# A change to a kernel

A Trainium2 kernel in Tile for eight cores. Each change is traced through the code before it is run; then its result is given, and at the end why.

## The inputs

From the reference program:

~~~python
kernel_name = 'mk_flamingo_gated_d1_seqx_r8_c3ecbb'
~~~

The reference program's inputs, by name, type and shape, before any split over the cores:

~~~text
x: bfloat16 [16, 256, 128]
ctx_512: bfloat16 [16, 64, 64]
g_xattn: bfloat16 [1]
g_ffn: bfloat16 [1]
L0_xattn_Wk: bfloat16 [128, 128]
L0_xattn_bk: bfloat16 [128]
L0_xattn_Wq: bfloat16 [128, 128]
L0_xattn_bq: bfloat16 [128]
L0_xattn_Wv: bfloat16 [128, 128]
L0_xattn_bv: bfloat16 [128]
L0_xattn_Wck: bfloat16 [64, 128]
L0_xattn_bck: bfloat16 [128]
L0_xattn_Wcq: bfloat16 [128, 128]
L0_xattn_bcq: bfloat16 [128]
L0_xattn_Wcv: bfloat16 [64, 128]
L0_xattn_bcv: bfloat16 [128]
L0_xattn_Wp: bfloat16 [128, 128]
L0_xattn_bp: bfloat16 [128]
L0_ffn_gate_w: bfloat16 [16, 128]
L0_ffn_w1: bfloat16 [16, 64, 128]
L0_ffn_w3: bfloat16 [16, 64, 128]
L0_ffn_w2: bfloat16 [16, 128, 64]
L0_ffn_sw1: bfloat16 [64, 128]
L0_ffn_sw3: bfloat16 [64, 128]
L0_ffn_sw2: bfloat16 [128, 64]
~~~

## The kernel

This version passes the check below.

~~~python
from contextlib import ExitStack
from concourse import mybir
from concourse.libnrt import CoreAddress
from concourse.replica_groups import get_dma_mask_from_physical, logical_to_physical_core_id
BF = mybir.dt.bfloat16
F32 = mybir.dt.float32
AF = mybir.ActivationFunctionType
OP = mybir.AluOpType
AX = mybir.AxisListType
ET = mybir.EngineType
SCALE = float(1.0 / 8.0 ** 0.5)
UNITS = [(0, 0), (0, 1), (1, 1), (1, 0)]
def input_shard_spec():
    eight = ("core_a", "core_b", "hbm")
    return {"x": (eight, None, None), "ctx_512": (eight, None, None)}
def kernel(tc, ins, outs):
    nc = tc.nc
    out = outs[0]
    X = {k.replace("L0_xattn_", "").replace("L0_ffn_", ""): v for k, v in ins.items()}
    with ExitStack() as es:
        cst = es.enter_context(tc.sbuf_pool(name="cst", bufs=1))
        wrk = es.enter_context(tc.sbuf_pool(name="wrk", bufs=2))
        pS = es.enter_context(tc.psum_pool(name="pS", bufs=2))
        pB = es.enter_context(tc.psum_pool(name="pB", bufs=1))
        def ct(shape, dt, name):
            return cst.tile(shape, dt, name=name, tag=name)
        def spair(dt=F32, n=512):
            return pS.tile([128, 2, n], dt, name="S", tag="S")
        def bank(dt=F32, n=512):
            return pB.tile([128, n], dt, name="bk", tag="bk", bufs=2)
        xp = ct([128, 2, 2, 128], BF, "xp")
        xv = X["x"][:, :, :].rearrange("b (w p) c -> p b w c", w=2)
        W = {n: ct([64 if n in ("Wck", "Wcv") else 128, 128], BF, "t" + n)
             for n in ("Wq", "Wk", "Wv", "Wcq", "Wck", "Wcv", "Wp")}
        ctxn = ct([128, 64], BF, "ctxn")
        bcol = ct([128, 4], BF, "bcol")
        gcol = ct([128, 2], BF, "gcol")
        bprow = ct([1, 128], BF, "bprow")
        gn = ct([16, 128], BF, "gn")
        w1n = ct([128, 9, 128], BF, "w1n")
        w3n = ct([128, 9, 128], BF, "w3n")
        w2n = ct([128, 17, 64], BF, "w2n")
        def ldw(q, n):
            q.dma_start(out=W[n][:], in_=X[n][:, :])
        nc.sync.dma_start(out=xp[:, 0], in_=xv[:, 0])
        ldw(nc.scalar, "Wk")
        nc.sync.dma_start(out=ctxn[:], in_=X["ctx_512"][:, :, :].flatten_outer_dims())
        ldw(nc.scalar, "Wq")
        nc.scalar.preload_act_table_set("natural_log_exp_and_others")
        ldw(nc.sync, "Wck")
        ldw(nc.sync, "Wcq")
        nc.sync.dma_start(out=xp[:, 1], in_=xv[:, 1])
        ldw(nc.sync, "Wv")
        ldw(nc.sync, "Wcv")
        nc.sync.dma_start(out=w3n[:, 0:8, :], in_=X["w3"][:, :, :].rearrange("e (q g) d -> (e q) g d", g=8))
        ldw(nc.sync, "Wp")
        nc.sync.dma_start(out=bprow[:], in_=X["bp"][:].unsqueeze(0))
        nc.sync.dma_start(out=w3n[0:64, 8, :], in_=X["sw3"][:, :])
        nc.sync.dma_start(out=gn[:], in_=X["gate_w"][:, :])
        nc.sync.dma_start(out=w1n[:, 0:8, :], in_=X["w1"][:, :, :].rearrange("e (q g) d -> (e q) g d", g=8))
        nc.sync.dma_start(out=w1n[0:64, 8, :], in_=X["sw1"][:, :])
        nc.sync.dma_start(out=w2n[:, 0:16, :], in_=X["w2"][:, :, :].rearrange("e d h -> d e h"))
        nc.sync.dma_start(out=w2n[:, 16, :], in_=X["sw2"][:, :])
        ident = ct([128, 128], BF, "ident")
        epst = ct([128, 2], F32, "epst")
        QM = ct([128, 2, 4, 256], BF, "QM")
        QC = ct([128, 2, 4, 256], BF, "QC")
        VB = ct([128, 2, 4, 8, 18], BF, "VB")
        VC = ct([128, 2, 8, 18], BF, "VC")
        tri = ct([128, 64], BF, "tri")
        ones1 = ct([1, 128], BF, "ones1")
        NP = 4
        P = [ct([128, 2, 512], BF, f"P{k}") for k in range(NP)]
        PC = [ct([128, 2, 512], BF, f"PC{k}") for k in range(2)]
        hm = ct([128, 4], F32, "hm")
        w2T = ct([128, 9, 128], BF, "w2T")
        nc.gpsimd.memset(ident[:], 1.0)
        nc.gpsimd.affine_select(out=ident[:], in_=ident[:], pattern=[[1, 128]], compare_op=OP.is_equal,
                                fill=0.0, base=0, channel_multiplier=-1)
        nc.vector.memset(epst[:, 0:1], 1e-5)
        nc.vector.memset(epst[:, 1:2], -0.5)
        nc.vector.memset(QM[:, 0], 0.0)
        nc.vector.memset(QC[:, 0], 0.0)
        nc.vector.reduce_sum(
            out=hm[:], in_=ident[:].rearrange("p (i j d) -> p j i d", j=4, d=8), axis=AX.XY)
        for i, n in ((0, "bq"), (1, "bcq")):
            nc.gpsimd.dma_start(out=bcol[:, i:i + 1], in_=X[n][:].unsqueeze(1))
        nc.gpsimd.memset(tri[:], 1.0)
        for h in range(2):
            nc.gpsimd.affine_select(out=tri[64 * h:64 * h + 64, :], in_=tri[64 * h:64 * h + 64, :], pattern=[[1, 64]],
                                    compare_op=OP.is_ge, fill=0.0, base=0, channel_multiplier=-1)
        nc.gpsimd.memset(VB[:, 0], 0.0)
        nc.gpsimd.memset(VC[:], 0.0)
        for h in range(2):
            sl = slice(64 * h, 64 * h + 64)
            nc.gpsimd.memset(VB[sl, 0, :, :, 9 * h + 8:9 * h + 9], 1.0)
            nc.gpsimd.memset(VC[sl, :, :, 9 * h + 8:9 * h + 9], 1.0)
        for k in range(NP):
            nc.gpsimd.memset(P[k][:, :, 0:64], 0.0)
        def late_consts():
            nc.gpsimd.memset(QM[:, 1], 0.0)
            nc.gpsimd.memset(QC[:, 1], 0.0)
            nc.gpsimd.memset(VB[:, 1], 0.0)
            for h in range(2):
                sl = slice(64 * h, 64 * h + 64)
                nc.gpsimd.memset(VB[sl, 1, :, :, 9 * h + 8:9 * h + 9], 1.0)
            for i, n in ((2, "bv"), (3, "bcv")):
                nc.gpsimd.dma_start(out=bcol[:, i:i + 1], in_=X[n][:].unsqueeze(1))
            nc.gpsimd.dma_start(out=gcol[:, 0:1], in_=X["g_xattn"][:].unsqueeze(0).broadcast_to([128, 1]))
            nc.gpsimd.dma_start(out=gcol[:, 1:2], in_=X["g_ffn"][:].unsqueeze(0).broadcast_to([128, 1]))
            nc.gpsimd.memset(ones1[:], 1.0)
            nc.gpsimd.memset(w1n[64:128, 8, :], 0.0)
            nc.gpsimd.memset(w3n[64:128, 8, :], 0.0)
            nc.gpsimd.memset(w2T[64:128, 8, :], 0.0)
        def stats(mv, w, src, tag):
            st = wrk.tile([128, 6], F32, name="st" + tag, tag="st")
            nc.vector.bn_stats(out=st[:], in_=src)
            nc.vector.bn_aggr(out=mv[:, w, :], in_=st[:])
        def rstd_pool(rs, var):
            nc.gpsimd.tensor_scalar(out=rs, in0=var, scalar1=epst[:, 0:1], scalar2=None, op0=OP.add)
            nc.gpsimd.tensor_tensor(out=rs, in0=rs, in1=epst[:, 1:2].broadcast_to(list(rs.shape)), op=OP.pow)
        def norm(dst, src, mean, rs):
            nc.vector.tensor_scalar(out=dst, in0=src, scalar1=mean, scalar2=rs, op0=OP.subtract, op1=OP.mult)
        xn = ct([128, 2, 2, 128], BF, "xn")
        xnT = ct([128, 2, 256], BF, "xnT")
        ctxT = ct([64, 128], BF, "ctxT")
        kT = ct([128, 2, 256], BF, "kT")
        qT = ct([128, 2, 2, 256], BF, "qT")
        kcT = ct([128, 128], BF, "kcT")
        KP = [ct([128, 2, 4, 2, 64], BF, f"KP{s}") for s in range(2)]
        KC = [ct([128, 2, 2, 64], BF, f"KC{s}") for s in range(2)]
        bcf = ct([128, 4], F32, "bcf")
        mvA = ct([128, 2, 2, 2], F32, "mvA")
        rsA = ct([128, 2, 2], F32, "rsA")
        def ln1_stats(b):
            for w in range(2):
                stats(mvA[:, b], w, xp[:, b, w, :], "a")
        def ln1_norm(b):
            for w in range(2):
                norm(xn[:, b, w, :], xp[:, b, w, :], mvA[:, b, w, 0:1], rsA[:, b, w:w + 1])
        def ln1_T(b):
            t = bank(BF, 1024)
            for w in range(2):
                nc.tensor.transpose(t[:, w * 128:w * 128 + 128], xn[:, b, w, :], ident[:])
            nc.vector.tensor_copy(xnT[:, b, :], t[:, 0:256])
        def kmask(b, s, eng):
            for h in range(2):
                eng.tensor_scalar(out=KP[s][:, b, :, h, :], in0=kT[:, b, :].rearrange("c (m k) -> c m k", k=64),
                                  scalar1=hm[:, 2 * s + h:2 * s + h + 1], scalar2=None, op0=OP.mult)
        def vproj(b):
            t = bank()
            for a in range(2):
                nc.tensor.matmul(t[:, a * 128:a * 128 + 128], lhsT=xnT[:, b, a * 128:a * 128 + 128], rhs=W["Wv"][:],
                                 start=True, stop=True)
            for h in range(2):
                for o in range(2):
                    src = t[64 * o:64 * o + 64, 0:256].rearrange("k (a p e d) -> k a p e d", a=2, e=2, d=8)[:, :, :, h, :]
                    dst = VB[64 * h:64 * h + 64, b].rearrange("k (a o) p e -> k a o p e", o=2)[:, :, o, :, 9 * h:9 * h + 8]
                    nc.vector.tensor_copy(dst, src)
        def vcproj():
            t = bank()
            nc.tensor.matmul(t[:, 0:128], lhsT=ctxT[:], rhs=W["Wcv"][:], start=True, stop=True)
            for h in range(2):
                for b in range(2):
                    src = t[64 * b:64 * b + 64, 0:128].rearrange("k (p e d) -> k p e d", e=2, d=8)[:, :, h, :]
                    nc.vector.tensor_copy(VC[64 * h:64 * h + 64, b, :, 9 * h:9 * h + 8], src)
        def qsplit(dst, src, b, engs):
            for i in range(4):
                rs = slice(32 * i, 32 * i + 32)
                engs[i].tensor_copy(dst[rs, b, i, :], src[rs, :])
        nctr = [0]
        class Item:
            pass
        def mk_item(u, kind, prs):
            it = Item()
            it.u, it.kind, it.prs = u, kind, prs
            return it
        def scores(it):
            b, qt = UNITS[it.u]
            q0 = 128 * qt
            S = it.S = spair()
            if it.kind == "C":
                it.P = PC[b]
                for pr in range(8):
                    i, s = pr // 2, pr % 2
                    nc.tensor.matmul(S[:, pr // 4, (pr % 4) * 128:(pr % 4) * 128 + 128],
                                     lhsT=KC[s][:, b].rearrange("c h k -> c (h k)"),
                                     rhs=QC[:, b, i, q0:q0 + 128], start=True, stop=True)
                nc.scalar.activation(out=it.P[:], in_=S[:], func=AF.Exp, scale=SCALE)
                return
            it.P = P[nctr[0] % NP]
            nctr[0] += 1
            if it.kind == "B":
                blocks = [(0, 64, 1, 64), (64, 128, 0, 0)]
                n = 320
            else:
                blocks = [(0, 64, 3, 192), (64, 128, 2, 128), (192, 128, 1, 128), (320, 128, 0, 128)]
                n = 448
            for x, pr in enumerate(it.prs):
                i, s = pr // 2, pr % 2
                for (c0, w, m, qa) in blocks:
                    nc.tensor.matmul(S[:, x, c0:c0 + w], lhsT=KP[s][:, b, m].rearrange("c h k -> c (h k)"),
                                     rhs=QM[:, b, i, qa:qa + w], start=True, stop=True)
                if it.kind == "B":
                    nc.tensor.matmul(S[:, x, 192:320], lhsT=KC[s][:, b].rearrange("c h k -> c (h k)"),
                                     rhs=QC[:, b, i, q0:q0 + 128], start=True, stop=True)
            nc.scalar.activation(out=it.P[:, :, 64:64 + n], in_=S[:, :, 0:n], func=AF.Exp, scale=SCALE)
        def mask(it, eng):
            if it.kind == "C":
                return
            mv_ = it.P[:, :, 64:192].rearrange("p i (a q) -> p i a q", q=64)
            eng.tensor_tensor(out=mv_, in0=mv_, in1=tri[:].unsqueeze(1).unsqueeze(1).broadcast_to([128, 2, 2, 64]),
                              op=OP.mult)
        Yt = {}
        def pv(it):
            b, qt = UNITS[it.u]
            if it.u not in Yt:
                Yt[it.u] = pB.tile([128, 2, 8, 18], F32, name="Y", tag="Y", bufs=1)
            Y = Yt[it.u]
            Pk = it.P
            if it.kind == "C":
                for pr in range(8):
                    nc.tensor.matmul(Y[:, 1, pr, :], lhsT=Pk[:, pr // 4, (pr % 4) * 128:(pr % 4) * 128 + 128],
                                     rhs=VC[:, b, pr, :], start=True, stop=True)
                return
            ms = [1, 0] if it.kind == "B" else [3, 2, 1, 0]
            for x, pr in enumerate(it.prs):
                for j, m in enumerate(ms):
                    nc.tensor.matmul(Y[:, 0, pr, :], lhsT=Pk[:, x, 128 * j:128 * j + 128], rhs=VB[:, b, m, pr, :],
                                     start=j == 0, stop=j == len(ms) - 1)
                if it.kind == "B":
                    nc.tensor.matmul(Y[:, 1, pr, :], lhsT=Pk[:, x, 256:384], rhs=VC[:, b, pr, :], start=True, stop=True)
        tg = ct([128, 2], F32, "tg")
        Wps = ct([128, 128], BF, "Wps")
        brow = ct([1, 128], BF, "brow")
        bvc = ct([128, 1], BF, "bvc")
        w1T = ct([128, 9, 128], BF, "w1T")
        w3T = ct([128, 9, 128], BF, "w3T")
        gT = ct([128, 16], BF, "gT")
        def gates():
            nc.scalar.activation(out=tg[:], in_=gcol[:], func=AF.Exp, scale=2.0)
            nc.vector.tensor_scalar(out=tg[:], in0=tg[:], scalar1=1.0, scalar2=None, op0=OP.add)
            nc.vector.reciprocal(tg[:], tg[:])
            nc.vector.tensor_scalar(out=tg[:], in0=tg[:], scalar1=-2.0, scalar2=1.0, op0=OP.mult, op1=OP.add)
            nc.vector.tensor_scalar(out=Wps[:], in0=W["Wp"][:], scalar1=tg[:, 0:1], scalar2=None, op0=OP.mult)
            nc.vector.tensor_tensor(out=bvc[:], in0=bcol[:, 2:3], in1=bcol[:, 3:4], op=OP.add)
        def bias_row():
            t = bank()
            nc.tensor.matmul(t[0:1, 0:128], lhsT=bvc[:], rhs=Wps[:], start=True, stop=True)
            nc.vector.scalar_tensor_tensor(out=brow[:], in0=bprow[:], scalar=tg[0:1, 0:1], in1=t[0:1, 0:128],
                                           op0=OP.mult, op1=OP.add)
        def wT(src, dst, g0, n):
            t = bank(BF, 1024)
            for g in range(n):
                nc.tensor.transpose(t[:, g * 128:g * 128 + 128], src[:, g0 + g, :], ident[:])
            nc.vector.tensor_copy(dst[:, g0:g0 + n, :].rearrange("p g c -> p (g c)"), t[:, 0:n * 128])
        def gTprep():
            t = bank(BF, 1024)
            nc.tensor.transpose(t[:, 0:16], gn[:], ident[0:16, 0:16])
            nc.vector.tensor_copy(gT[:], t[:, 0:16])
        def w2prep(part):
            t = bank(BF, 1024)
            if part < 2:
                w2v = w2n[:, 0:16, :].rearrange("d e (q g) -> d g e q", g=8)
                for g in range(4):
                    nc.tensor.transpose(t[:, g * 128:g * 128 + 128], w2v[:, 4 * part + g, :, :], ident[:])
                nc.vector.tensor_scalar(out=w2T[:, 4 * part:4 * part + 4, :].rearrange("p g c -> p (g c)"),
                                        in0=t[:, 0:512], scalar1=tg[:, 1:2], scalar2=None, op0=OP.mult)
            else:
                nc.tensor.transpose(t[0:64, 0:128], w2n[:, 16, :], ident[:])
                nc.vector.tensor_scalar(out=w2T[0:64, 8, :], in0=t[0:64, 0:128], scalar1=tg[0:64, 1:2], scalar2=None,
                                        op0=OP.mult)
        x1 = pB.tile([128, 4, 128], F32, name="x1", tag="x1", bufs=1)
        res = ct([128, 4, 128], BF, "res")
        def chain(u, last):
            b, qt = UNITS[u]
            Y = Yt[u]
            rc = wrk.tile([128, 2, 16], F32, name="rc", tag="rc")
            yn = wrk.tile([128, 2, 128], BF, name="yn", tag="yn")
            yv = Y[:].rearrange("p s a (e d) -> p s (a e) d", d=9)
            nc.vector.reciprocal(rc[:], yv[:, :, :, 8])
            nc.vector.tensor_tensor(out=yn[:].rearrange("p s (h d) -> p s h d", d=8), in0=yv[:, :, :, 0:8],
                                    in1=rc[:].unsqueeze(3).broadcast_to([128, 2, 16, 8]), op=OP.mult)
            xo = x1[:, u, :]
            nc.tensor.matmul(xo, lhsT=ident[:], rhs=xp[:, b, qt, :], start=u == 0, stop=False, skip_group_check=True)
            nc.tensor.matmul(xo, lhsT=ones1[:], rhs=brow[:], start=False, stop=False, skip_group_check=True)
            yield
            t = bank()
            for s in range(2):
                nc.tensor.matmul(t[:, 0:128], lhsT=yn[:, s, :], rhs=ident[:], start=s == 0, stop=s == 1)
            yT = wrk.tile([128, 128], BF, name="yT", tag="yT")
            nc.vector.tensor_copy(yT[:], t[:, 0:128])
            yield
            nc.tensor.matmul(xo, lhsT=yT[:], rhs=Wps[:], start=False, stop=False, skip_group_check=True)
            mv = wrk.tile([128, 1, 2], F32, name="mv", tag="mv")
            rs = wrk.tile([128, 1], F32, name="rs", tag="rs")
            stats(mv, 0, xo, "b")
            rstd_pool(rs[:], mv[:, 0, 1:2])
            x2 = wrk.tile([128, 128], BF, name="x2", tag="x2")
            norm(x2[:], xo, mv[:, 0, 0:1], rs[:])
            yield
            t = bank(BF, 1024)
            nc.tensor.transpose(t[:, 0:128], x2[:], ident[:])
            x2T = ct([128, 128], BF, f"x2T{u}")
            nc.vector.tensor_copy(x2T[:], t[:, 0:128])
            yield
            lg = bank()
            nc.tensor.matmul(lg[:, 0:16], lhsT=x2T[:], rhs=gT[:], start=True, stop=True)
            m8 = wrk.tile([128, 8], F32, name="m8", tag="m8")
            sh = wrk.tile([128, 16], F32, name="sh", tag="sh")
            ex = wrk.tile([128, 16], F32, name="ex", tag="ex")
            th = wrk.tile([128, 16], F32, name="th", tag="th")
            sm = wrk.tile([128, 1], F32, name="sm", tag="sm")
            nc.vector.max(out=m8[:], in_=lg[:, 0:16])
            nc.vector.tensor_scalar(out=sh[:], in0=lg[:, 0:16], scalar1=m8[:, 0:1], scalar2=None, op0=OP.subtract)
            if not last:
                nc.scalar.activation(out=ex[:], in_=sh[:], func=AF.Exp)
            else:
                den = wrk.tile([128, 16], F32, name="den", tag="den")
                nc.scalar.activation(out=ex[:], in_=sh[:], func=AF.Tanh, scale=0.5)
                nc.vector.tensor_scalar(out=den[:], in0=ex[:], scalar1=-1.0, scalar2=1.0, op0=OP.mult, op1=OP.add)
                nc.vector.reciprocal(den[:], den[:])
                nc.vector.scalar_tensor_tensor(out=ex[:], in0=ex[:], scalar=1.0, in1=den[:], op0=OP.add, op1=OP.mult)
            yield
            nc.vector.scalar_tensor_tensor(out=th[:], in0=lg[:, 0:16], scalar=m8[:, 3:4], in1=ex[:], op0=OP.is_ge,
                                           op1=OP.mult, accum_out=sm[:])
            nc.vector.reciprocal(sm[:], sm[:])
            cmb = wrk.tile([128, 16, 8], BF, name="cmb", tag="cmb")
            nc.vector.tensor_scalar(out=cmb[:], in0=th[:].unsqueeze(2).broadcast_to([128, 16, 8]), scalar1=sm[:],
                                    scalar2=None, op0=OP.mult)
            yield
            t = bank()
            nc.tensor.matmul(t[:, 0:128], lhsT=cmb[:].rearrange("p e r -> p (e r)"), rhs=ident[:], start=True, stop=True)
            cB = ct([128, 128], BF, f"cB{u}")
            nc.vector.tensor_copy(cB[:], t[:, 0:128])
            yield
            h3 = [bank(), bank()]
            uu = ct([128, 9, 128], BF, f"uu{u}")
            for k in range(2):
                for g in range(4):
                    nc.tensor.matmul(h3[k][:, g * 128:g * 128 + 128], lhsT=w3T[:, 4 * k + g, :], rhs=x2T[:],
                                     start=True, stop=True)
                nc.vector.tensor_tensor(out=uu[:, 4 * k:4 * k + 4, :], in0=h3[k][:].rearrange("p (g t) -> p g t", g=4),
                                        in1=cB[:].unsqueeze(1).broadcast_to([128, 4, 128]), op=OP.mult)
                if not last:
                    yield
            t = bank()
            nc.tensor.matmul(t[:, 0:128], lhsT=w3T[:, 8, :], rhs=x2T[:], start=True, stop=True)
            nc.vector.tensor_copy(uu[:, 8, :], t[:, 0:128])
            done[u] = (x2T, uu)
            yield
        done = {}
        sil = {}
        def moe_h1(u):
            x2T, uu = done[u]
            S = spair()
            for g in range(8):
                nc.tensor.matmul(S[:, g // 4, (g % 4) * 128:(g % 4) * 128 + 128], lhsT=w1T[:, g, :], rhs=x2T[:],
                                 start=True, stop=True)
            t = bank()
            nc.tensor.matmul(t[:, 0:128], lhsT=w1T[:, 8, :], rhs=x2T[:], start=True, stop=True)
            sl = wrk.tile([128, 9, 128], BF, name="sil", tag="sil")
            nc.scalar.activation(out=sl[:, 0:8, :].rearrange("p (b g) c -> p b (g c)", b=2), in_=S[:], func=AF.Silu)
            nc.scalar.activation(out=sl[:, 8, :], in_=t[:, 0:128], func=AF.Silu)
            sil[u] = sl
        def moe_out(u, eng):
            x2T, uu = done[u]
            act = wrk.tile([128, 9, 128], BF, name="act", tag="act")
            for g0, n in ((0, 4), (4, 5)):
                eng.tensor_tensor(out=act[:, g0:g0 + n, :], in0=uu[:, g0:g0 + n, :], in1=sil[u][:, g0:g0 + n, :],
                                  op=OP.mult)
                for g in range(g0, g0 + n):
                    nc.tensor.matmul(x1[:, u, :], lhsT=act[:, g, :], rhs=w2T[:, g, :], start=False, stop=g == 8,
                                     skip_group_check=True)
            nc.vector.tensor_copy(res[:, u, :], x1[:, u, :])
        ev0 = ct([128, 8, 3, 128], BF, "ev0")
        ev1 = ct([128, 8, 128], BF, "ev1")
        t = bank(BF, 1024)
        nc.tensor.transpose(t[0:64, 0:128], ctxn[:], ident[:])
        ln1_stats(0)
        nc.scalar.activation(out=rsA[:, 0], in_=mvA[:, 0, :, 1], func=AF.Ln, bias=epst[:, 0:1])
        nc.scalar.activation(out=rsA[:, 0], in_=rsA[:, 0], func=AF.Exp, scale=-0.5)
        nc.vector.tensor_copy(ctxT[:], t[0:64, 0:128])
        ln1_norm(0)
        t = bank()
        nc.tensor.matmul(t[:, 0:128], lhsT=W["Wck"][:], rhs=ctxT[:], start=True, stop=True)
        nc.scalar.copy(kcT[:], t[:, 0:128])
        ln1_T(0)
        nc.vector.tensor_copy(bcf[:, 0:2], bcol[:, 0:2])
        for s in range(2):
            for h in range(2):
                nc.gpsimd.tensor_scalar(out=KC[s][:, :, h, :], in0=kcT[:].rearrange("c (b k) -> c b k", k=64),
                                        scalar1=hm[:, 2 * s + h:2 * s + h + 1], scalar2=None, op0=OP.mult)
        t = spair()
        tq = spair()
        nc.tensor.matmul(t[:, 0, 0:256], lhsT=W["Wk"][:], rhs=xnT[:, 0, :], start=True, stop=True)
        nc.tensor.matmul(tq[:, 0, 0:256], lhsT=W["Wq"][:], rhs=xnT[:, 0, :], start=True, stop=True)
        nc.tensor.matmul(tq[:, 1, 0:256], lhsT=W["Wcq"][:], rhs=xnT[:, 0, :], start=True, stop=True)
        nc.vector.tensor_copy(kT[:, 0, :], t[:, 0, 0:256])
        def qev(j, i, eng):
            r = slice(32 * i, 32 * i + 32)
            dst = (QM, QC)[j]
            if eng is nc.scalar:
                nc.scalar.activation(out=dst[r, 0, i, :], in_=tq[r, j, 0:256], func=AF.Identity, bias=bcf[r, j:j + 1])
            else:
                eng.tensor_scalar(out=dst[r, 0, i, :], in0=tq[r, j, 0:256], scalar1=bcf[r, j:j + 1], scalar2=None,
                                  op0=OP.add)
        qev(0, 0, nc.scalar)
        qev(1, 0, nc.scalar)
        kmask(0, 0, nc.vector)
        kmask(0, 1, nc.vector)
        qev(0, 1, nc.scalar)
        qev(1, 1, nc.vector)
        qev(0, 2, nc.vector)
        qev(1, 2, nc.vector)
        qev(0, 3, nc.vector)
        qev(1, 3, nc.vector)
        def proj1():
            t = bank()
            nc.tensor.matmul(t[:, 0:256], lhsT=W["Wk"][:], rhs=xnT[:, 1, :], start=True, stop=True)
            nc.vector.tensor_copy(kT[:, 1, :], t[:, 0:256])
            kmask(1, 0, nc.vector)
            kmask(1, 1, nc.vector)
        def proj1q():
            t = bank()
            for j, n in enumerate(("Wq", "Wcq")):
                nc.tensor.matmul(t[:, j * 256:j * 256 + 256], lhsT=W[n][:], rhs=xnT[:, 1, :], start=True, stop=True)
                nc.vector.tensor_scalar(out=qT[:, 1, j, :], in0=t[:, j * 256:j * 256 + 256], scalar1=bcf[:, j:j + 1],
                                        scalar2=None, op0=OP.add)
            for j, dst in enumerate((QC, QM)):
                qsplit(dst, qT[:, 1, 1 - j, :], 1, [nc.vector] * 4)
        items = []
        for u, (b, qt) in enumerate(UNITS):
            if qt == 0:
                items += [mk_item(u, "B", (2 * k, 2 * k + 1)) for k in range(4)]
            else:
                items += [mk_item(u, "C", ())] + [mk_item(u, "A", (2 * k, 2 * k + 1)) for k in range(4)]
        fill = {
            0: [lambda: vproj(0), vcproj, lambda: ln1_stats(1), lambda: rstd_pool(rsA[:, 1], mvA[:, 1, :, 1]), late_consts],
            1: [lambda: ln1_norm(1)],
            2: [lambda: ln1_T(1)],
            3: [proj1, lambda: vproj(1)],
            4: [gates, proj1q],
            5: [bias_row, lambda: wT(w3n, w3T, 0, 4)],
            6: [gTprep, lambda: wT(w3n, w3T, 4, 5)],
        }
        chains = []
        chain_at = {6: 0, 11: 1, 16: 2}
        later = [lambda: wT(w1n, w1T, 0, 4), lambda: wT(w1n, w1T, 4, 5), lambda: w2prep(0), lambda: w2prep(1),
                 lambda: w2prep(2)]
        with tc.collective(replica_groups=[list(range(8))], shared_outs=[ev0[:], ev1[:]], sems=2) as cc:
            for k, it in enumerate(items):
                scores(it)
                mask(it, nc.gpsimd)
                for f in fill.get(k, []):
                    f()
                for c in chains:
                    next(c, None)
                if k >= 9 and later:
                    later.pop(0)()
                if k >= 2:
                    pv(items[k - 2])
                if k - 2 in (3, 8, 13):
                    c = chain({3: 0, 8: 1, 13: 2}[k - 2], False)
                    next(c)
                    chains.append(c)
            pv(items[-2])
            pv(items[-1])
            for c in chains:
                for _ in c:
                    pass
            for f in later:
                f()
            c3 = chain(3, True)
            next(c3)
            moe_h1(0)
            next(c3)
            next(c3)
            moe_h1(1)
            next(c3)
            moe_out(0, nc.gpsimd)
            next(c3)
            moe_h1(2)
            next(c3)
            moe_out(1, nc.gpsimd)
            next(c3)
            moe_out(2, nc.gpsimd)
            for _ in c3:
                pass
            moe_h1(3)
            ov = out[:, :, :].rearrange("(r b) (w p) c -> p b w r c", b=2, w=2)
            def send(idx):
                src = (res[:, 0:3, :], res[:, 3, :])[idx]
                dst = (ev0, ev1)[idx]
                for arm in tc.SwitchCoreId([ET.Pool, ET.SP]):
                    r = arm.logical % 8
                    base = arm.logical - r
                    ph = [logical_to_physical_core_id(base + k, arm.node_id_4) for k in range(8)]
                    if r != 0:
                        tgt = CoreAddress.from_physical(ph[0])
                        cc.remote_dma(dst[:, r], src, remote_sem=cc.sems[idx],
                                      pid=tgt.pnc, routing_id=tgt.rid,
                                      dma_engine_mask=get_dma_mask_from_physical(ph[r], ph[0]))
                    else:
                        for x, u in enumerate(((0, 1, 2), (3,))[idx]):
                            b, qt = UNITS[u]
                            nc.sync.dma_start(out=ov[:, b, qt, 0], in_=res[:, u, :])
                        if idx == 0:
                            cc.wait_entry_barrier(synchronizes=[ev0[:], ev1[:]])
                        tot = sum(bin(get_dma_mask_from_physical(ph[k], ph[0])).count("1") for k in range(1, 8))
                        cc.wait_inc(cc.sems[idx], tot, acquire=[dst[:]])
                        for x, u in enumerate(((0, 1, 2), (3,))[idx]):
                            b, qt = UNITS[u]
                            src1 = ev0[:, 1:8, x, :] if idx == 0 else ev1[:, 1:8, :]
                            nc.sync.dma_start(out=ov[:, b, qt, 1:8], in_=src1)
            send(0)
            moe_out(3, nc.vector)
            send(1)
~~~

## The check

Each version is built for the chip and then run in the instruction-level simulator with its race detector on. The run must end, and the outputs must be finite and agree with the reference within bounds. A version can fail by a data race, a semaphore race, a deadlock, NaN or inf, wrong values, a read of memory that it has not written, or a refusal by the build. The simulator fills memory that was never written with NaN and refuses most reads of bytes that still belong to an earlier tile. Tile gives a tile its slot at its first write; tiles of one tag take their slots in the order in which the code first writes them, while other ready work may be reordered; a deadlock over slots is found when the kernel is built.

## Change 1, to the kernel above

~~~diff
--- before.py
+++ after.py
@@ -18,6 +18,7 @@
     out = outs[0]
     X = {k.replace("L0_xattn_", "").replace("L0_ffn_", ""): v for k, v in ins.items()}
     with ExitStack() as es:
+        es.enter_context(tc.manual_schedule())
         cst = es.enter_context(tc.sbuf_pool(name="cst", bufs=1))
         wrk = es.enter_context(tc.sbuf_pool(name="wrk", bufs=2))
         pS = es.enter_context(tc.psum_pool(name="pS", bufs=2))
@@ -35,6 +36,7 @@
         ctxn = ct([128, 64], BF, "ctxn")
         bcol = ct([128, 4], BF, "bcol")
         gcol = ct([128, 2], BF, "gcol")
+        brow2 = ct([1, 2, 128], BF, "brow2")
         bprow = ct([1, 128], BF, "bprow")
         gn = ct([16, 128], BF, "gn")
         w1n = ct([128, 9, 128], BF, "w1n")
@@ -45,16 +47,22 @@
         nc.sync.dma_start(out=xp[:, 0], in_=xv[:, 0])
         ldw(nc.scalar, "Wk")
         nc.sync.dma_start(out=ctxn[:], in_=X["ctx_512"][:, :, :].flatten_outer_dims())
-        ldw(nc.scalar, "Wq")
         nc.scalar.preload_act_table_set("natural_log_exp_and_others")
         ldw(nc.sync, "Wck")
+        ldw(nc.sync, "Wq")
+        nc.sync.dma_start(out=brow2[:, 0, :], in_=X["bq"][:].unsqueeze(0))
         ldw(nc.sync, "Wcq")
+        nc.sync.dma_start(out=brow2[:, 1, :], in_=X["bcq"][:].unsqueeze(0))
         nc.sync.dma_start(out=xp[:, 1], in_=xv[:, 1])
         ldw(nc.sync, "Wv")
         ldw(nc.sync, "Wcv")
+        ldw(nc.sync, "Wp")
+        nc.sync.dma_start(out=gcol[:, 0:1], in_=X["g_xattn"][:].unsqueeze(0).broadcast_to([128, 1]))
+        nc.sync.dma_start(out=gcol[:, 1:2], in_=X["g_ffn"][:].unsqueeze(0).broadcast_to([128, 1]))
+        for i, n in ((2, "bv"), (3, "bcv")):
+            nc.sync.dma_start(out=bcol[:, i:i + 1], in_=X[n][:].unsqueeze(1))
+        nc.sync.dma_start(out=bprow[:], in_=X["bp"][:].unsqueeze(0))
         nc.sync.dma_start(out=w3n[:, 0:8, :], in_=X["w3"][:, :, :].rearrange("e (q g) d -> (e q) g d", g=8))
-        ldw(nc.sync, "Wp")
-        nc.sync.dma_start(out=bprow[:], in_=X["bp"][:].unsqueeze(0))
         nc.sync.dma_start(out=w3n[0:64, 8, :], in_=X["sw3"][:, :])
         nc.sync.dma_start(out=gn[:], in_=X["gate_w"][:, :])
         nc.sync.dma_start(out=w1n[:, 0:8, :], in_=X["w1"][:, :, :].rearrange("e (q g) d -> (e q) g d", g=8))
@@ -63,12 +71,11 @@
         nc.sync.dma_start(out=w2n[:, 16, :], in_=X["sw2"][:, :])
         ident = ct([128, 128], BF, "ident")
         epst = ct([128, 2], F32, "epst")
-        QM = ct([128, 2, 4, 256], BF, "QM")
-        QC = ct([128, 2, 4, 256], BF, "QC")
+        QQ = ct([128, 2, 4, 2, 256], BF, "QQ")
         VB = ct([128, 2, 4, 8, 18], BF, "VB")
         VC = ct([128, 2, 8, 18], BF, "VC")
         tri = ct([128, 64], BF, "tri")
-        ones1 = ct([1, 128], BF, "ones1")
+        ones1 = ct([1, 256], BF, "ones1")
         NP = 4
         P = [ct([128, 2, 512], BF, f"P{k}") for k in range(NP)]
         PC = [ct([128, 2, 512], BF, f"PC{k}") for k in range(2)]
@@ -79,45 +86,30 @@
                                 fill=0.0, base=0, channel_multiplier=-1)
         nc.vector.memset(epst[:, 0:1], 1e-5)
         nc.vector.memset(epst[:, 1:2], -0.5)
-        nc.vector.memset(QM[:, 0], 0.0)
-        nc.vector.memset(QC[:, 0], 0.0)
-        nc.vector.reduce_sum(
-            out=hm[:], in_=ident[:].rearrange("p (i j d) -> p j i d", j=4, d=8), axis=AX.XY)
-        for i, n in ((0, "bq"), (1, "bcq")):
-            nc.gpsimd.dma_start(out=bcol[:, i:i + 1], in_=X[n][:].unsqueeze(1))
+        nc.vector.memset(ones1[:], 1.0)
+        nc.vector.memset(QQ[:, 0], 0.0)
+        nc.vector.memset(QQ[:, 1], 0.0)
+        nc.gpsimd.memset(VB[:], 0.0)
+        nc.gpsimd.memset(VC[:], 0.0)
+        for h in range(2):
+            sl = slice(64 * h, 64 * h + 64)
+            nc.gpsimd.memset(VB[sl, :, :, :, 9 * h + 8:9 * h + 9], 1.0)
+            nc.gpsimd.memset(VC[sl, :, :, 9 * h + 8:9 * h + 9], 1.0)
         nc.gpsimd.memset(tri[:], 1.0)
         for h in range(2):
             nc.gpsimd.affine_select(out=tri[64 * h:64 * h + 64, :], in_=tri[64 * h:64 * h + 64, :], pattern=[[1, 64]],
                                     compare_op=OP.is_ge, fill=0.0, base=0, channel_multiplier=-1)
-        nc.gpsimd.memset(VB[:, 0], 0.0)
-        nc.gpsimd.memset(VC[:], 0.0)
-        for h in range(2):
-            sl = slice(64 * h, 64 * h + 64)
-            nc.gpsimd.memset(VB[sl, 0, :, :, 9 * h + 8:9 * h + 9], 1.0)
-            nc.gpsimd.memset(VC[sl, :, :, 9 * h + 8:9 * h + 9], 1.0)
         for k in range(NP):
             nc.gpsimd.memset(P[k][:, :, 0:64], 0.0)
-        def late_consts():
-            nc.gpsimd.memset(QM[:, 1], 0.0)
-            nc.gpsimd.memset(QC[:, 1], 0.0)
-            nc.gpsimd.memset(VB[:, 1], 0.0)
-            for h in range(2):
-                sl = slice(64 * h, 64 * h + 64)
-                nc.gpsimd.memset(VB[sl, 1, :, :, 9 * h + 8:9 * h + 9], 1.0)
-            for i, n in ((2, "bv"), (3, "bcv")):
-                nc.gpsimd.dma_start(out=bcol[:, i:i + 1], in_=X[n][:].unsqueeze(1))
-            nc.gpsimd.dma_start(out=gcol[:, 0:1], in_=X["g_xattn"][:].unsqueeze(0).broadcast_to([128, 1]))
-            nc.gpsimd.dma_start(out=gcol[:, 1:2], in_=X["g_ffn"][:].unsqueeze(0).broadcast_to([128, 1]))
-            nc.gpsimd.memset(ones1[:], 1.0)
-            nc.gpsimd.memset(w1n[64:128, 8, :], 0.0)
-            nc.gpsimd.memset(w3n[64:128, 8, :], 0.0)
-            nc.gpsimd.memset(w2T[64:128, 8, :], 0.0)
+        nc.gpsimd.memset(w1n[64:128, 8, :], 0.0)
+        nc.gpsimd.memset(w3n[64:128, 8, :], 0.0)
+        nc.gpsimd.memset(w2T[64:128, 8, :], 0.0)
         def stats(mv, w, src, tag):
             st = wrk.tile([128, 6], F32, name="st" + tag, tag="st")
             nc.vector.bn_stats(out=st[:], in_=src)
             nc.vector.bn_aggr(out=mv[:, w, :], in_=st[:])
         def rstd_pool(rs, var):
-            nc.gpsimd.tensor_scalar(out=rs, in0=var, scalar1=epst[:, 0:1], scalar2=None, op0=OP.add)
+            nc.vector.tensor_scalar(out=rs, in0=var, scalar1=1e-5, scalar2=None, op0=OP.add)
             nc.gpsimd.tensor_tensor(out=rs, in0=rs, in1=epst[:, 1:2].broadcast_to(list(rs.shape)), op=OP.pow)
         def norm(dst, src, mean, rs):
             nc.vector.tensor_scalar(out=dst, in0=src, scalar1=mean, scalar2=rs, op0=OP.subtract, op1=OP.mult)
@@ -125,11 +117,9 @@
         xnT = ct([128, 2, 256], BF, "xnT")
         ctxT = ct([64, 128], BF, "ctxT")
         kT = ct([128, 2, 256], BF, "kT")
-        qT = ct([128, 2, 2, 256], BF, "qT")
-        kcT = ct([128, 128], BF, "kcT")
+        qT = ct([128, 512], BF, "qT")
         KP = [ct([128, 2, 4, 2, 64], BF, f"KP{s}") for s in range(2)]
         KC = [ct([128, 2, 2, 64], BF, f"KC{s}") for s in range(2)]
-        bcf = ct([128, 4], F32, "bcf")
         mvA = ct([128, 2, 2, 2], F32, "mvA")
         rsA = ct([128, 2, 2], F32, "rsA")
         def ln1_stats(b):
@@ -164,10 +154,16 @@
                 for b in range(2):
                     src = t[64 * b:64 * b + 64, 0:128].rearrange("k (p e d) -> k p e d", e=2, d=8)[:, :, h, :]
                     nc.vector.tensor_copy(VC[64 * h:64 * h + 64, b, :, 9 * h:9 * h + 8], src)
-        def qsplit(dst, src, b, engs):
-            for i in range(4):
-                rs = slice(32 * i, 32 * i + 32)
-                engs[i].tensor_copy(dst[rs, b, i, :], src[rs, :])
+        def qproj(b):
+            t = bank()
+            for j, n in enumerate(("Wq", "Wcq")):
+                o = t[:, 256 * j:256 * j + 256]
+                nc.tensor.matmul(o, lhsT=W[n][:], rhs=xnT[:, b, :], start=True, stop=False)
+                nc.tensor.matmul(o, lhsT=brow2[:, j, :], rhs=ones1[:], start=False, stop=True)
+            return t
+        def qgroup(b, i):
+            r = slice(32 * i, 32 * i + 32)
+            return r, QQ[r, b, i].rearrange("p j q -> p (j q)")
         nctr = [0]
         class Item:
             pass
@@ -185,7 +181,7 @@
                     i, s = pr // 2, pr % 2
                     nc.tensor.matmul(S[:, pr // 4, (pr % 4) * 128:(pr % 4) * 128 + 128],
                                      lhsT=KC[s][:, b].rearrange("c h k -> c (h k)"),
-                                     rhs=QC[:, b, i, q0:q0 + 128], start=True, stop=True)
+                                     rhs=QQ[:, b, i, 1, q0:q0 + 128], start=True, stop=True)
                 nc.scalar.activation(out=it.P[:], in_=S[:], func=AF.Exp, scale=SCALE)
                 return
             it.P = P[nctr[0] % NP]
@@ -200,10 +196,10 @@
                 i, s = pr // 2, pr % 2
                 for (c0, w, m, qa) in blocks:
                     nc.tensor.matmul(S[:, x, c0:c0 + w], lhsT=KP[s][:, b, m].rearrange("c h k -> c (h k)"),
-                                     rhs=QM[:, b, i, qa:qa + w], start=True, stop=True)
+                                     rhs=QQ[:, b, i, 0, qa:qa + w], start=True, stop=True)
                 if it.kind == "B":
                     nc.tensor.matmul(S[:, x, 192:320], lhsT=KC[s][:, b].rearrange("c h k -> c (h k)"),
-                                     rhs=QC[:, b, i, q0:q0 + 128], start=True, stop=True)
+                                     rhs=QQ[:, b, i, 1, q0:q0 + 128], start=True, stop=True)
             nc.scalar.activation(out=it.P[:, :, 64:64 + n], in_=S[:, :, 0:n], func=AF.Exp, scale=SCALE)
         def mask(it, eng):
             if it.kind == "C":
@@ -283,7 +279,7 @@
                                     in1=rc[:].unsqueeze(3).broadcast_to([128, 2, 16, 8]), op=OP.mult)
             xo = x1[:, u, :]
             nc.tensor.matmul(xo, lhsT=ident[:], rhs=xp[:, b, qt, :], start=u == 0, stop=False, skip_group_check=True)
-            nc.tensor.matmul(xo, lhsT=ones1[:], rhs=brow[:], start=False, stop=False, skip_group_check=True)
+            nc.tensor.matmul(xo, lhsT=ones1[:, 0:128], rhs=brow[:], start=False, stop=False, skip_group_check=True)
             yield
             t = bank()
             for s in range(2):
@@ -313,7 +309,7 @@
             sm = wrk.tile([128, 1], F32, name="sm", tag="sm")
             nc.vector.max(out=m8[:], in_=lg[:, 0:16])
             nc.vector.tensor_scalar(out=sh[:], in0=lg[:, 0:16], scalar1=m8[:, 0:1], scalar2=None, op0=OP.subtract)
-            if not last:
+            if u < 2:
                 nc.scalar.activation(out=ex[:], in_=sh[:], func=AF.Exp)
             else:
                 den = wrk.tile([128, 16], F32, name="den", tag="den")
@@ -375,118 +371,114 @@
             nc.vector.tensor_copy(res[:, u, :], x1[:, u, :])
         ev0 = ct([128, 8, 3, 128], BF, "ev0")
         ev1 = ct([128, 8, 128], BF, "ev1")
+        items = []
+        for u, (b, qt) in enumerate(UNITS):
+            if qt == 0:
+                items += [mk_item(u, "B", (2 * k, 2 * k + 1)) for k in range(4)]
+            else:
+                items += [mk_item(u, "C", ())] + [mk_item(u, "A", (2 * k, 2 * k + 1)) for k in range(4)]
         t = bank(BF, 1024)
         nc.tensor.transpose(t[0:64, 0:128], ctxn[:], ident[:])
         ln1_stats(0)
         nc.scalar.activation(out=rsA[:, 0], in_=mvA[:, 0, :, 1], func=AF.Ln, bias=epst[:, 0:1])
         nc.scalar.activation(out=rsA[:, 0], in_=rsA[:, 0], func=AF.Exp, scale=-0.5)
         nc.vector.tensor_copy(ctxT[:], t[0:64, 0:128])
+        nc.vector.reduce_sum(
+            out=hm[:], in_=ident[:].rearrange("p (i j d) -> p j i d", j=4, d=8), axis=AX.XY)
         ln1_norm(0)
-        t = bank()
-        nc.tensor.matmul(t[:, 0:128], lhsT=W["Wck"][:], rhs=ctxT[:], start=True, stop=True)
-        nc.scalar.copy(kcT[:], t[:, 0:128])
-        ln1_T(0)
-        nc.vector.tensor_copy(bcf[:, 0:2], bcol[:, 0:2])
+        tkc = bank()
+        nc.tensor.matmul(tkc[:, 0:128], lhsT=W["Wck"][:], rhs=ctxT[:], start=True, stop=True)
         for s in range(2):
             for h in range(2):
-                nc.gpsimd.tensor_scalar(out=KC[s][:, :, h, :], in0=kcT[:].rearrange("c (b k) -> c b k", k=64),
-                                        scalar1=hm[:, 2 * s + h:2 * s + h + 1], scalar2=None, op0=OP.mult)
-        t = spair()
-        tq = spair()
-        nc.tensor.matmul(t[:, 0, 0:256], lhsT=W["Wk"][:], rhs=xnT[:, 0, :], start=True, stop=True)
-        nc.tensor.matmul(tq[:, 0, 0:256], lhsT=W["Wq"][:], rhs=xnT[:, 0, :], start=True, stop=True)
-        nc.tensor.matmul(tq[:, 1, 0:256], lhsT=W["Wcq"][:], rhs=xnT[:, 0, :], start=True, stop=True)
-        nc.vector.tensor_copy(kT[:, 0, :], t[:, 0, 0:256])
-        def qev(j, i, eng):
-            r = slice(32 * i, 32 * i + 32)
-            dst = (QM, QC)[j]
-            if eng is nc.scalar:
-                nc.scalar.activation(out=dst[r, 0, i, :], in_=tq[r, j, 0:256], func=AF.Identity, bias=bcf[r, j:j + 1])
-            else:
-                eng.tensor_scalar(out=dst[r, 0, i, :], in0=tq[r, j, 0:256], scalar1=bcf[r, j:j + 1], scalar2=None,
-                                  op0=OP.add)
-        qev(0, 0, nc.scalar)
-        qev(1, 0, nc.scalar)
+                nc.scalar.activation(out=KC[s][:, :, h, :], in_=tkc[:, 0:128].rearrange("c (b k) -> c b k", k=64),
+                                     func=AF.Copy, scale=hm[:, 2 * s + h:2 * s + h + 1])
+        ln1_T(0)
+        t = bank()
+        nc.tensor.matmul(t[:, 0:256], lhsT=W["Wk"][:], rhs=xnT[:, 0, :], start=True, stop=True)
+        tq = qproj(0)
+        nc.vector.tensor_copy(kT[:, 0, :], t[:, 0:256])
+        for i in range(2):
+            r, dst = qgroup(0, i)
+            nc.scalar.copy(dst, tq[r, :])
         kmask(0, 0, nc.vector)
         kmask(0, 1, nc.vector)
-        qev(0, 1, nc.scalar)
-        qev(1, 1, nc.vector)
-        qev(0, 2, nc.vector)
-        qev(1, 2, nc.vector)
-        qev(0, 3, nc.vector)
-        qev(1, 3, nc.vector)
-        def proj1():
+        for i in range(2, 4):
+            r, dst = qgroup(0, i)
+            nc.vector.tensor_copy(dst, tq[r, :])
+        def kproj1():
             t = bank()
             nc.tensor.matmul(t[:, 0:256], lhsT=W["Wk"][:], rhs=xnT[:, 1, :], start=True, stop=True)
             nc.vector.tensor_copy(kT[:, 1, :], t[:, 0:256])
             kmask(1, 0, nc.vector)
             kmask(1, 1, nc.vector)
-        def proj1q():
-            t = bank()
-            for j, n in enumerate(("Wq", "Wcq")):
-                nc.tensor.matmul(t[:, j * 256:j * 256 + 256], lhsT=W[n][:], rhs=xnT[:, 1, :], start=True, stop=True)
-                nc.vector.tensor_scalar(out=qT[:, 1, j, :], in0=t[:, j * 256:j * 256 + 256], scalar1=bcf[:, j:j + 1],
-                                        scalar2=None, op0=OP.add)
-            for j, dst in enumerate((QC, QM)):
-                qsplit(dst, qT[:, 1, 1 - j, :], 1, [nc.vector] * 4)
-        items = []
-        for u, (b, qt) in enumerate(UNITS):
-            if qt == 0:
-                items += [mk_item(u, "B", (2 * k, 2 * k + 1)) for k in range(4)]
-            else:
-                items += [mk_item(u, "C", ())] + [mk_item(u, "A", (2 * k, 2 * k + 1)) for k in range(4)]
+        def qproj1():
+            t = qproj(1)
+            nc.vector.tensor_copy(qT[:], t[:])
+            for i in range(4):
+                r, dst = qgroup(1, i)
+                nc.vector.tensor_copy(dst, qT[r, :])
         fill = {
-            0: [lambda: vproj(0), vcproj, lambda: ln1_stats(1), lambda: rstd_pool(rsA[:, 1], mvA[:, 1, :, 1]), late_consts],
-            1: [lambda: ln1_norm(1)],
-            2: [lambda: ln1_T(1)],
-            3: [proj1, lambda: vproj(1)],
-            4: [gates, proj1q],
-            5: [bias_row, lambda: wT(w3n, w3T, 0, 4)],
-            6: [gTprep, lambda: wT(w3n, w3T, 4, 5)],
+            1: [lambda: vproj(0), vcproj],
+            2: [lambda: ln1_stats(1), lambda: rstd_pool(rsA[:, 1], mvA[:, 1, :, 1])],
+            4: [lambda: ln1_norm(1)],
+            5: [lambda: ln1_T(1), gates],
+            6: [kproj1, lambda: vproj(1)],
+            7: [bias_row, qproj1],
+            8: [gTprep, lambda: wT(w3n, w3T, 0, 4)],
+            9: [lambda: wT(w3n, w3T, 4, 5)],
+            10: [lambda: wT(w1n, w1T, 0, 4)],
+            11: [lambda: wT(w1n, w1T, 4, 5)],
+            12: [lambda: w2prep(0)],
+            13: [lambda: w2prep(1)],
+            14: [lambda: w2prep(2)],
         }
         chains = []
-        chain_at = {6: 0, 11: 1, 16: 2}
-        later = [lambda: wT(w1n, w1T, 0, 4), lambda: wT(w1n, w1T, 4, 5), lambda: w2prep(0), lambda: w2prep(1),
-                 lambda: w2prep(2)]
+        tail_start = len(items)
         with tc.collective(replica_groups=[list(range(8))], shared_outs=[ev0[:], ev1[:]], sems=2) as cc:
             for k, it in enumerate(items):
                 scores(it)
                 mask(it, nc.gpsimd)
+                if k >= 2:
+                    pv(items[k - 2])
+                for c in chains:
+                    next(c, None)
                 for f in fill.get(k, []):
                     f()
-                for c in chains:
-                    next(c, None)
-                if k >= 9 and later:
-                    later.pop(0)()
-                if k >= 2:
-                    pv(items[k - 2])
                 if k - 2 in (3, 8, 13):
                     c = chain({3: 0, 8: 1, 13: 2}[k - 2], False)
                     next(c)
                     chains.append(c)
             pv(items[-2])
             pv(items[-1])
-            for c in chains:
-                for _ in c:
-                    pass
-            for f in later:
-                f()
             c3 = chain(3, True)
             next(c3)
+            c1, c2 = chains[1], chains[2]
             moe_h1(0)
             next(c3)
+            next(c1, None)
+            next(c2, None)
+            next(c3)
+            next(c1, None)
+            next(c2, None)
+            moe_out(0, nc.gpsimd)
+            next(c3)
+            next(c1, None)
+            next(c2, None)
+            next(c1, None)
+            next(c2, None)
             next(c3)
             moe_h1(1)
-            next(c3)
-            moe_out(0, nc.gpsimd)
+            next(c2, None)
+            next(c3)
+            moe_out(1, nc.gpsimd)
+            next(c2, None)
+            for _ in c2:
+                pass
             next(c3)
             moe_h1(2)
-            next(c3)
-            moe_out(1, nc.gpsimd)
-            next(c3)
-            moe_out(2, nc.gpsimd)
             for _ in c3:
                 pass
+            moe_out(2, nc.gpsimd)
             moe_h1(3)
             ov = out[:, :, :].rearrange("(r b) (w p) c -> p b w r c", b=2, w=2)
             def send(idx):
~~~

### Trace

1. The diff, hunk by hunk.
 - `tc.manual_schedule()` is entered, so the written order is the order kept on each engine.
 - New `brow2` [1,2,128] bf16. The loads of `Wq`, `Wp`, `gcol`, `bcol[:,2:4]` and `bprow` change place or queue.
 - `QM`/`QC` become `QQ` [128,2,4,2,256]; `ones1` grows to [1,256].
 - Constant memsets move to the start; `late_consts` is gone. `rstd_pool` does its add on VectorE.
 - `qT` becomes [128,512]; `kcT` and `bcf` vanish.
 - `qsplit` gives way to `qproj`/`qgroup` (tag "bk").
 - Score operands read `QQ[..., 0, ...]` and `QQ[..., 1, ...]`.
 - The bias matmul of `chain` takes `ones1[:, 0:128]`; the tanh branch serves u = 2 and 3.
 - The prologue writes `KC` straight from `tkc`. `fill` is renumbered, `pv` and the chains move ahead of the fills, and the tail interleaves c1, c2 and c3.

2. Prologue operands. `hm` is reduced from `ident` before the `KC` activations read it as `scale`; a per-partition scale pointer is a form ScalarE takes, by the Trainium skill's ScalarE page. `qproj` multiplies `brow2[:, j, :]` (one partition, 128 columns) by `ones1[:]` (one partition, 256 columns) into 256 columns. Each j opens its group with `start=True` and closes it before the next opens, so clearing the bank's bits at j=1 harms no open sum: columns 0:256 are finished, and their data stays. Writers exist: two sync DMAs fill `brow2`, and a VectorE memset fills `ones1`.

3. "bk" slots in the prologue (two slots). The order is ctx transpose, `tkc`, `ln1_T`, Wk product, `tq`. The ctx tile ends at the `ctxT` copy, before `tkc` is written. `tkc` ends at the four ScalarE activations, before `ln1_T`. Then Wk and `tq` hold both slots, Wk's ends at the `kT` copy, and `tq`'s ends at the `qgroup` copies. No third tile is needed between. PSUM is 2x2 banks for "S", 2 for "bk", 1 for "Y" and 1 for "x1", which is 8.

4. `QQ` bytes. `QQ[r, b, i]` is 2x256 contiguous elements, so `"p j q -> p (j q)"` gives 512 matching `tq[r, :]` of 512 fp32. Zeros come from the two VectorE memsets over all of `QQ`. Batch 1 is filled by `qproj1` at k=7; the first item with b=1 is item 9. Is `KP` for b=1 there too? `kproj1` runs at k=6, after `ln1_T(1)` at k=5. Both are in time.

5. `VB`/`VC` for the first `pv`. `vproj(0)` and `vcproj` sit in fill 1; `pv(items[0])` is at k=2, after it. `vproj(1)` is at k=6; item 9 is consumed at k=11. In order.

6. Items: u0 has 0-3, u1 has 4-8, u2 has 9-13, u3 has 14-17, 18 in all. "Y" has one slot. `pv(items[3])` runs at k=5, and the chain for u0 starts at the end of k=5, reading `Y[0]`. `pv(items[4])`, the first write of the next "Y", is at k=6. The same holds at k=10/11 and k=15/16. No slot cycle here.

7. The moved gate and bias code. Who writes what `chain(0)` reads in its first segment? The loop body for k=5 now runs: `scores(items[5])`, `mask`, `pv(items[3])`, no chains yet, then fill 5, `[lambda: ln1_T(1), gates]`, then `if k - 2 in (3, 8, 13)` holds and `c = chain(0, False)`, `next(c)`.

8. `next(c)` runs to the first `yield`. Before that yield stand the reciprocal, the multiply, the `xp` matmul and `nc.tensor.matmul(xo, lhsT=ones1[:, 0:128], rhs=brow[:], start=False, ...)`. So the matmul on `brow` is issued at k=5.

9. The only line that writes `brow` is `scalar_tensor_tensor(out=brow[:], ...)` in `bias_row`. In the new table it is `7: [bias_row, qproj1]`. It is thus reached two trips later. Previously it was `5: [bias_row, ...]`, ahead of the chain start within the same trip.

10. Could another writer cover it? `brow2` is a different tile with its own tag. `brow` is `ct([1, 128], BF, "brow")`, with no memset and no DMA. Could scheduling move the read after the write? The later write is a write-after-read with respect to this matmul, so a tracker would hold the write behind the read, and manual scheduling keeps the written order on each engine anyway. TensorE also starts and completes matmuls in program order. The read therefore meets unwritten bytes on every schedule. If it went on, NaN would enter `x1[:, 0, :]`, and from there the statistics, `x2` and `res`.

11. Remaining segments. A non-last chain has ten segments, the last one eight. Chain 0: segments 2-10 at k=6..14; its `gT` (k=8) precedes segment 5 (k=9), and `w3T` (k=8, 9) precedes segment 8 (k=12). Its `lg` lives from k=9 to k=10, with one `wT` tile beside it: two slots, enough. Chain 1 starts at k=10 and reaches segment 8 at k=17; chain 2 starts at k=15 and reaches segment 3. For both, `brow` is long written.

12. Tail. c1 runs segments 9 and 10, so `done[1]` is set before `moe_h1(1)`. c2's `lg` (segment 5) is live while c3's segment 4 takes one "bk" tile, and it is freed in c2's segment 6 before c3's `lg` appears. c3's `lg` is live during `moe_h1(1)` and c2's segment 8, each with one tile at a time. `done[2]` is set by `for _ in c2` before `moe_h1(2)`. "sil" has two slots, and no three are alive. No deadlock arises.

13. Weighing. The scores, slots and tail close. The certain fault is the read of `brow` at k=5 against its first write at k=7. It is forecast to show as a read of memory never written; a build refusal of the unallocated tile or a NaN report are the lesser alternatives.

Verdict before the run: it reads memory that it has not written, or goes out of bounds (chance of passing: 3 in 100).

### Result

The version read memory that it had not written, or went out of bounds.

~~~text
concourse.bass_interp.WorkerFailure: Worker process crashed during simulation: 1 (exit code 1), 2 (exit code 1), 3 (exit code 1), 4 (exit code 1), 5 (exit code 1), 6 (exit code 1), 7 (exit code 1), 8 (exit code 1)
Worker 1 raised RuntimeError: Attempt to read data for sbuf tensor brow_201 (id: 51) accessed memory that's uninitialized
(The other workers' errors are in this exception's `raised`, and on stderr.)
~~~

## Trying a fix

Steps 7 to 10 found this fault: `brow_201` is the tile `brow`, read at k=5 by the first segment of chain 0 and first written by `bias_row` at k=7. All eight workers fail alike. `bias_row` must run after `gates` and before that chain starts.

~~~diff
--- before.py
+++ after.py
@@ -422,7 +422,7 @@
             2: [lambda: ln1_stats(1), lambda: rstd_pool(rsA[:, 1], mvA[:, 1, :, 1])],
             4: [lambda: ln1_norm(1)],
-            5: [lambda: ln1_T(1), gates],
+            5: [lambda: ln1_T(1), gates, bias_row],
             6: [kproj1, lambda: vproj(1)],
-            7: [bias_row, qproj1],
+            7: [qproj1],
             8: [gTprep, lambda: wT(w3n, w3T, 0, 4)],
             9: [lambda: wT(w3n, w3T, 4, 5)],
~~~

`gates` writes `Wps`, `bvc` and `tg` just before `bias_row` reads them, and `brow` is written before `next(c)` in the same trip. The extra "bk" tile at k=5 follows the one of `ln1_T(1)` and ends at the `brow` write; no `lg` is alive yet, so two slots suffice. `qproj1` still precedes item 9. The remaining risk lies in the interleaved tail or the collective sends, which the failed run may not have reached. Chance of passing: 88 in 100.

The patched version passed the check.

The run confirms that `bias_row` in entry 5, behind `gates`, closes the fault, and that the interleaved tail and the sends pass the check; the patched version was not run on a chip. The patch cures: the matmul gets the computed bias. It gives up only the later place of `bias_row`. The try's "All eight workers fail alike" goes beyond the message, which shows eight exits with code 1 but only worker 1's error text.

## Why change 1 failed

A matmul's read of an SBUF tile needs an earlier write in the code; the rule comes from the check's description and the message. In the kernel before the change, `5: [bias_row, ...]` ran ahead of `next(c)` in the same trip and protected the same matmul, with `gates` one entry earlier.

A chip (not run) would be harmed: unit 0 would accumulate whatever `brow`'s bytes held into `x1[:, 0, :]`. Units 1 and 2 start at k=10 and k=15, after the write.

The trace in hindsight. The forecast was right, and steps 7 to 9 decided it. Recounting agrees with the trace on the chains: ten segments for a non-last chain and eight for the last, `gT` at k=8 before segment 5 at k=9, chain 1 at segment 8 and chain 2 at segment 3 in trip 17. The failing run ended at `brow`, so beyond the tail's slots, which the build had already accepted, it says nothing of the tail. The patched version keeps that tail and the slot counts unchanged, moving only `bias_row`, with its "bk" tile, from k=7 to k=5; its pass settles those doubts for the check only.

To carry over. When a fill table's entries are renumbered, find for each moved producer the first trip in which a generator or helper reads its tile, including reads before that generator's first `yield`, and compare the two trips; where they are the same trip, compare the order of the calls within it.
